# A change to a kernel

A Trainium2 kernel in raw Bass. Each change is traced through the code before it is run; then its result is given, and at the end why.

## The inputs

From the reference program:

~~~python
kernel_name = 'mk_gnn_preln_d4_gnn_r16_dd09b7'
~~~

The reference program's inputs, by name, type and shape:

~~~text
x: float32 [6250, 128]
src: int32 [106250]
dst: int32 [106250]
edge_type_500: int32 [106250]
L0_gnn_rel_emb: float32 [500, 128]
L0_gnn_W_neighbor: float32 [128, 128]
L0_gnn_loop_weight: float32 [128, 128]
L1_gnn_W_in: float32 [128, 256]
L1_gnn_b_in: float32 [256]
L1_gnn_router_W: float32 [3, 512, 8]
L1_gnn_router_b: float32 [3, 8]
L1_gnn_weak_W: float32 [3, 4, 256, 256]
L1_gnn_weak_b: float32 [3, 4, 256]
L1_gnn_strong_W1: float32 [3, 4, 256, 512]
L1_gnn_strong_b1: float32 [3, 4, 512]
L1_gnn_strong_W2: float32 [3, 4, 512, 256]
L1_gnn_strong_b2: float32 [3, 4, 256]
L1_gnn_conf_W: float32 [3, 256, 1]
L1_gnn_conf_b: float32 [3, 1]
L1_gnn_W_out: float32 [256, 128]
L1_gnn_b_out: float32 [128]
L2_gnn_W1: float32 [128, 128]
L2_gnn_b1: float32 [128]
L2_gnn_W2: float32 [128, 1]
L2_gnn_b2: float32 [1]
L2_gnn_W4: float32 [128, 128]
L2_gnn_b4: float32 [128]
L3_gnn_Wl: float32 [3, 128, 128]
L3_gnn_bl: float32 [3, 128]
L3_gnn_Wr: float32 [3, 128, 128]
~~~

## The kernel

This version passes the check below. Parts that the changes do not touch are left out, as marked.

~~~python
import concourse.bass as bass
from concourse import mybir
from contextlib import ExitStack, contextmanager
N = 6250
E = 106250
D = 128
H = 256
RELS = 500
NE = 8
NW = 4
P = 128
GROUP = 4
# ... lines 13 to 24 left out
ROW = GROUP * P
# ... lines 26 to 34 left out
REL_BLOCKS = -(-RELS // P)
# ... lines 36 to 40 left out
CHUNKS = 7
BLOCKS_PER_CHUNK = NODE_BLOCKS // CHUNKS
HALF_COLS = BLOCKS_PER_CHUNK * P // 2
# ... lines 44 to 58 left out
FIRST_BLOCKS = 4
# ... lines 60 to 64 left out
FP = mybir.dt.float32
F16 = mybir.dt.float16
B16 = mybir.dt.bfloat16
PARTS = 3
# ... lines 69 to 92 left out
        self.eng, self.sem, self.n = eng, sem, 0
# ... lines 94 to 99 left out
        self.sem, self.names = sem, names.split()
# ... lines 101 to 108 left out
    def done(self, name, ins, wait=False):
        assert self.mine.names[self.next] == name, (self.mine.names[self.next], name)
        self.next += 1
        ins.then_inc(self.mine.sem, 1)
        if wait:
            self.need(self.mine, name)
# ... lines 115 to 120 left out
def gnn_kernel(nc, t, out):
    ctx = ExitStack()
    with ctx:
# ... lines 124 to 132 left out
        def sbuf(name, shape, dt=FP):
            uses[0] += 1
            return nc.sbuf_tensor(f"{name}_{uses[0]}", shape, dt)
# ... lines 136 to 160 left out
        iota_row0 = sb("iota_row0", [P, P])
        iota_row = sb("iota_row", [P, WIN])
        iota_col0 = sb("iota_col0", [P, 1])
# ... lines 164 to 175 left out
        big = wide.enter_context(nc.sbuf_tensor("big", [P, 2, 10288], FP))
# ... lines 177 to 181 left out
        def setup():
            with ExitStack() as tmp:
# ... lines 184 to 205 left out
                rest = (E - whole) // ROW
# ... lines 207 to 209 left out
                with phase(nc, bank, "zeroed", "loaded", "filled", "pool_own", "consts", "own_s", "masked",
# ... lines 211 to 214 left out
                    def _(sp):
# ... lines 216 to 218 left out
                        sp.dma_start(irow[1][:, cols:TCOLS], vecs[1][E - ROW:E].rearrange("(o j) -> o j", o=1)
                                     .to_broadcast((P, ROW))).then_inc(filled, 16)
# ... lines 221 to 270 left out
                    def _(dve):
# ... lines 272 to 312 left out
                        nc.vector.tensor_tensor(last_col, last_col, iota_col0[0:NB, :], ALU.subtract).then_inc(asked, 1)
# ... lines 314 to 369 left out
        def edge_pass(table, width, work, edge_net=None, prologue=None):
            n_sums = width // D
            rounds = nc.values_load(more[0:1, 0:1], min_val=0, max_val=NPAD // WIN) + 1
            with ExitStack() as tmp:
# ... lines 374 to 397 left out
                def programs(block, sems, loop):
# ... lines 399 to 470 left out
                    def _(act):
# ... lines 472 to 487 left out
                        def tile(i, k):
                            g, q = divmod(k, GROUP)
                            if edge_net and q == 0:
# ... lines 491 to 496 left out
                                nc.scalar.activation(weight[:, g % 2, :], dot[:, g % 2, :], ACT.Sigmoid,
                                                     bias=b2).then_inc(sem["weight_done"], 1)
# ... lines 499 to 514 left out
                    def _(dve):
# ... lines 516 to 519 left out
                        def one_hots(i, h):
# ... lines 521 to 527 left out
                            nc.vector.tensor_tensor(onehot[:, h, :, :], places, cols, ALU.is_equal).then_inc(onehot_ready, 1)
# ... lines 529 to 659 left out
        class Work:
# ... lines 661 to 708 left out
            def fold_dve(self, dve):
# ... lines 710 to 731 left out
            def cut_dve(self, m, x, left, cut):
                m.done("cut0", nc.vector.tensor_copy(cut[0], x), wait=True)
                m.done("left", nc.vector.tensor_tensor(left, x, cut[0], ALU.subtract), wait=True)
                m.done("cut1", nc.vector.tensor_copy(cut[1], left), wait=True)
# ... lines 736 to 756 left out
        class Layer0(Work):
            PE = "agg_w deg_col h_t h_wl"
            ACT = "sums_in cleared deg_root norm_root h_row"
            DVE = ("deg_sb deg1 recip rdeg norm scaled_agg h_t_sb joined new_x "
# ... lines 761 to 763 left out
            def buffers(self, tmp):
                s = {n: tmp.enter_context(sbuf(n, [P, w])) for n, w in
                     (("h", D), ("x", D), ("agg", P), ("deg", P), ("ht", P), ("u", D), ("col", 4),
                      ("st", 12), ("h2", D), ("left", D))}
                s["cut"] = tmp.enter_context(sbuf("cut", [P, PARTS, D], B16))
                p = {n: tmp.enter_context(psum(n, [P, 512])) for n in ("pa", "pb", "pc")}
                return s, p
            def on_sp(self, sp, m, i, b, added):
                s, _ = self.b
                self.loads(m, [(s["h"][:, :], rows_of(rows128[0], b)), (s["x"][:, :], rows_of(x_first, b))])
                m.need(self.dve, "rdeg")
# ... lines 775 to 783 left out
            def on_act(self, act, m, i, b, added):
# ... lines 785 to 794 left out
                m.done("deg_root", nc.scalar.activation(s["col"][:, 2:3], s["col"][:, 1:2], ACT.Sqrt))
                yield 7
                yield from self.norm_act(m, s["x"][:, :], s["st"], s["h2"][:, :], 8)
            def on_dve(self, dve, m, i, b, added):
                s, p = self.b
                col = s["col"]
# ... lines 801 to 803 left out
                m.done("deg1", nc.vector.tensor_scalar(col[:, 1:2], p["pb"][:, P:P + 1], 1.0, None, ALU.max), wait=True)
                m.done("recip", nc.vector.reciprocal(col[:, 0:1], col[:, 1:2]), wait=True)
                m.done("rdeg", nc.vector.scalar_tensor_tensor(out=node_rdeg[:, bass.ds(b, 1)], in0=node_deg[:, bass.ds(b, 1)],
                                                              scalar=1.0, in1=col[:, 0:1], op0=ALU.min, op1=ALU.mult))
                yield 4
                m.need(self.act, "deg_root")
                m.done("norm", nc.vector.reciprocal(col[:, 3:4], col[:, 2:3]), wait=True)
                m.need(self.pe, "agg_w")
                m.done("scaled_agg", nc.vector.tensor_scalar(s["u"][:, :], p["pb"][:, 0:D], col[:, 3:4], None, ALU.mult))
# ... lines 813 to 824 left out
                self.cut_dve(m, s["h2"][:, :], s["left"][:, :], [s["cut"][:, c, :] for c in range(PARTS)])
# ... lines 826 to 838 left out
        class Layer1(Work):
            LATE = True
            LOADS = 3
            ROUTED = "logits"
            ROUTE = "agg biased0 logits_sb top topi topf diff neg_conf biased1 plus1 recips gate0 gate1 pick0 pick1 gates "
            PE = "h_t weak0 logits weak1 up0 up1 down0 up2 down1 up3"
# ... lines 845 to 851 left out
            def buffers(self, tmp):
                s = {n: tmp.enter_context(sbuf(n, sh)) for n, sh in
                     (("h", [P, H]), ("ht", [P, 2, P]), ("agg", [P, 2, P]), ("rdeg", [P, P]), ("lg", [P, NE + 1]),
                      ("top", [P, 8]), ("topf", [P, 2]), ("col", [P, 8]), ("ecol", [P, 2]), ("g1", [P, NE]),
                      ("g2", [P, NE]), ("gate", [P, NE]), ("weak", [P, NW, H]), ("strong", [P, 2, 4, P]),
                      ("row", [P, H]), ("left", [P, H]))}
                s["topi"] = tmp.enter_context(sbuf("topi", [P, 8], U32))
                s["hp"] = tmp.enter_context(sbuf("hp", [P, PARTS * H], B16))
                s["cut"] = tmp.enter_context(sbuf("cut", [P, PARTS * H], B16))
                p = {"hid": tmp.enter_context(psum("hid", [P, 3, 512])), "y": tmp.enter_context(psum("y", [P, 2, 512])),
# ... lines 862 to 864 left out
            def on_sp(self, sp, m, i, b, added):
                s, _ = self.b
                m.need_before(self.dve, "mix0")
                self.loads(m, [(s["h"][:, :], rows_of(rows256[self.cur], b)), (s["rdeg"][:, :], bcast_vec(rdeg_dram[bass.ds(b * P, P)])),
                               (s["hp"][:, :], rows_of(parts256[self.cur], b))])
                yield RING
            def route_act(self, act, m, b):
# ... lines 872 to 886 left out
                m.done("exps", nc.scalar.activation(s["ecol"][:, :], s["col"][:, 0:2], ACT.Exp))
# ... lines 888 to 894 left out
            def relu_strong(self, m, e):
# ... lines 896 to 901 left out
                bank_at = (2, 0, 1, 2)[e]
                for j in range(4):
                    ins = nc.scalar.activation(s["strong"][:, e % 2, j, :], p["hid"][:, bank_at, j * P:(j + 1) * P],
                                               ACT.Relu, bias=self.w["s1_b"][:, e, j:j + 1])
# ... lines 906 to 911 left out
            def mix(self, m, name, out, expert, e, so_far):
                m.done(name, nc.vector.scalar_tensor_tensor(out=out, in0=expert, scalar=self.b[0]["gate"][:, e:e + 1],
                                                            in1=so_far, op0=ALU.mult, op1=ALU.add), wait=True)
            def aggregate(self, m, b):
                s = self.b[0]
                m.done("agg", nc.vector.tensor_tensor(s["agg"][:, :, :], acc[:, :, bass.ds(b * P, P)],
                                                      s["rdeg"][:, :].unsqueeze(1).to_broadcast([P, 2, P]), ALU.mult))
# ... lines 919 to 922 left out
            def route_dve(self, dve, m, b, added):
                s, p = self.b
                col = s["col"]
# ... lines 926 to 933 left out
                def biased(q):
                    m.need(self.pe, f"weak{q}")
                    m.done(f"biased{q}", nc.vector.tensor_tensor(
                        s["weak"][:, 2 * q:2 * q + 2, :], p["hid"][:, q, :].rearrange("p (e f) -> p e f", f=H),
# ... lines 938 to 941 left out
                lg = s["lg"][:, 0:NE]
                m.done("logits_sb", nc.vector.tensor_tensor(s["lg"][:, :], p["route"][:, 0:NE + 1],
# ... lines 944 to 949 left out
                m.done("diff", nc.vector.tensor_tensor(col[:, 0:1], s["top"][:, 1:2], s["top"][:, 0:1], ALU.subtract))
                m.done("neg_conf", nc.vector.tensor_scalar(col[:, 1:2], s["lg"][:, NE:NE + 1], -1.0, None, ALU.mult))
# ... lines 952 to 955 left out
                m.done("plus1", nc.vector.tensor_scalar(col[:, 2:4], s["ecol"][:, :], 1.0, None, ALU.add), wait=True)
                m.done("recips", nc.vector.reciprocal(col[:, 4:6], col[:, 2:4]), wait=True)
                m.done("gate0", nc.vector.tensor_tensor(col[:, 6:7], col[:, 4:5], col[:, 5:6], ALU.mult), wait=True)
                m.done("gate1", nc.vector.tensor_tensor(col[:, 7:8], col[:, 6:7], s["ecol"][:, 0:1], ALU.mult), wait=True)
                m.done("pick0", nc.vector.tensor_scalar(s["g1"][:, :], iota_row0[:, 0:NE], s["topf"][:, 0:1], col[:, 6:7],
                                                        ALU.is_equal, ALU.mult))
                m.done("pick1", nc.vector.tensor_scalar(s["g2"][:, :], iota_row0[:, 0:NE], s["topf"][:, 1:2], col[:, 7:8],
                                                        ALU.is_equal, ALU.mult), wait=True)
                m.done("gates", nc.vector.tensor_tensor(s["gate"][:, :], s["g1"][:, :], s["g2"][:, :], ALU.add), wait=True)
            def on_dve(self, dve, m, i, b, added):
                s, p = self.b
                row = s["row"][:, :]
# ... lines 968 to 970 left out
                for e in range(NW):
                    self.mix(m, f"down_b{e}", row, self.w["down_b"][:, e, :], NW + e, row if e else s["h"][:, :])
                m.need(self.act, "relu_w0")
                self.mix(m, "mix0", row, s["weak"][:, 0, :], 0, row)
                self.mix(m, "mix1", row, s["weak"][:, 1, :], 1, row)
                yield 8
                m.need(self.act, "relu_w1")
                self.mix(m, "mix2", row, s["weak"][:, 2, :], 2, row)
                self.mix(m, "mix3", row, s["weak"][:, 3, :], 3, row)
                yield 10
                m.need(self.pe, "down0")
                self.mix(m, "mix4", row, p["y"][:, 0, 0:H], NW, row)
                yield 13
                m.need(self.pe, "down1")
                self.mix(m, "mix5", row, p["y"][:, 1, 0:H], NW + 1, row)
# ... lines 986 to 991 left out
            def up(self, m, e):
# ... lines 993 to 997 left out
                bank_at = (2, 0, 1, 2)[e]
                for j in range(4):
                    for k in range(2):
                        ins = nc.tensor.matmul(p["hid"][:, bank_at, j * P:(j + 1) * P], w["s1"][:, k, e, j * P:(j + 1) * P],
                                               s["agg"][:, k, :], start=(k == 0), stop=(k == 1))
                m.done(f"up{e}", ins)
            def route_pe(self, pe, m, routed):
# ... lines 1005 to 1017 left out
                def weak(q):
                    m.need_before(self.act, f"relu{q + 1}")
                    hid = p["hid"][:, q, :]
                    for k in range(2):
                        ins = nc.tensor.matmul(hid, s["agg"][:, k, :],
# ... lines 1023 to 1032 left out
                for k in range(4):
                    ins = nc.tensor.matmul(p["route"][:, 0:NE + 1], cols[k], w["router"][:, k, :], start=(k == 0),
                                           stop=(k == 3))
                m.done("logits", ins)
# ... lines 1037 to 1066 left out
            def late_sp(self, sp, m, i, b):
                s, _ = self.b
                m.need(self.dve2, "next_row")
                self.stored(m, [(rows_of(rows256[self.nxt], b), s["row"][:, :])])
# ... lines 1071 to 1082 left out
            def late_dve(self, dve, m, i, b):
                s, p = self.b
                row = s["row"][:, :]
                yield 1
                m.need(self.pe2, "down2")
                self.mix(m, "mix6", row, p["y"][:, 0, 0:H], NW + 2, row)
                yield 2
                m.need(self.pe2, "down3")
                self.mix(m, "next_row", row, p["y"][:, 1, 0:H], NW + 3, row)
                self.cut_dve(m, row, s["left"][:, :], [s["cut"][:, c * H:(c + 1) * H] for c in range(PARTS)])
# ... lines 1093 to 1101 stand in the diff
            PE = "h_t weak0 logits h_in weak1 up0 up1 down0 up2 down1 up3"
            DVE = ROUTE + "down_b0 down_b1 down_b2 down_b3 mix0 mix1 mix2 mix3 mix4 mix5"
            def __init__(self, nxt, w, w_in, b_in):
                super().__init__(None, nxt, w)
                self.w_in, self.b_in = w_in, b_in
            def buffers(self, tmp):
# ... lines 1108 to 1125 stand in the diff
                p["route"] = p["misc"][:, 0:H]
                return s, p
            def raw(self, n, a):
                w = self.w
                if n < 2:
                    return w["weak"][:, a, 2 * n:2 * n + 2, :].rearrange("p e f -> p (e f)")
                return w["s1"][:, a, n - 2, :]
            def fold_pe(self, pe):
                s, p, w = *self.b, self.w
                one = [0]
                def done(ins):
                    ins.then_inc(self.sem["fold_pe"], 1)
                def weights(n):
                    if n >= 3:
                        pe.wait_ge(self.sem["fold_act"], n - 1)
                    for a in range(2):
                        ins = nc.tensor.matmul(p["hid"][:, n % 3, :], w["turned_in"][:, a, :], self.raw(n, a),
                                               start=(a == 0), stop=(a == 1))
                    done(ins)
                def biases(n):
# ... lines 1146 to 1152 stand in the diff
                    nc.tensor.transpose(p["misc"][:, a * P:(a + 1) * P], self.w_in[:, a * P:(a + 1) * P], ident[:, :])
                for a in range(2):
                    ins = nc.tensor.transpose(p["misc"][:, (2 + a) * P:(3 + a) * P], self.b_in[:, a * P:(a + 1) * P], ident[:, :])
                done(ins)
                pe.wait_ge(self.sem["fold_act"], 1)
# ... lines 1158 to 1161 left out
                yield 14
                pe.wait_ge(self.sem["small_loaded"], w["small"])
                for to, lhs, at in ((0, 0, 0), (16, 0, 2), (32, 2, 0)):
                    for a in range(2):
                        ins = nc.tensor.matmul(p["misc"][:, to:to + NE + 1], w["turned_in"][:, lhs + a, :], w["router"][:, at + a, :],
# ... lines 1167 to 1173 stand in the diff
                s, p, w = *self.b, self.w
                act.wait_ge(self.sem["fold_pe"], 1)
                nc.scalar.copy(w["turned_in"], p["misc"].rearrange("p (a j) -> p a j", j=P)).then_inc(self.sem["fold_act"], 1)
                for n in range(2 + NW):
                    yield 2 + 2 * n
                    act.wait_ge(self.sem["fold_pe"], 2 * n + 2)
                    to = w["weak_in"][:, 2 * n:2 * n + 2, :].rearrange("p e f -> p (e f)") if n < 2 else w["s1_in"][:, n - 2, :]
                    nc.scalar.copy(to, p["hid"][:, n % 3, :]).then_inc(self.sem["fold_act"], 1)
# ... lines 1182 to 1190 stand in the diff
                    own(nc.vector.tensor_copy(piece, value))
                    own(nc.vector.scalar_tensor_tensor(out=rest, in0=piece, scalar=s["above0"][:, :], in1=value,
                                                       op0=ALU.mult, op1=ALU.add))
                    own(nc.vector.tensor_copy(piece, rest))
                    own(nc.vector.scalar_tensor_tensor(out=rest, in0=piece, scalar=s["above1"][:, :], in1=rest,
                                                       op0=ALU.mult, op1=ALU.add))
                    nc.vector.tensor_copy(s["bias"][:, at:at + n], rest).then_inc(self.sem["fold_dve"], 1)
                dve.sem_inc(self.sem["fold_dve"], 1)
# ... lines 1199 to 1211 stand in the diff
            def on_sp(self, sp, m, i, b, added):
                s, _ = self.b
                m.need_before(self.dve, "logits_sb")
                self.loads(m, [(s["rdeg"][:, :], bcast_vec(rdeg_dram[bass.ds(b * P, P)])), (s["hp"][:, :], rows_of(parts128[1], b))])
                yield RING
            def route_act(self, act, m, b):
# ... lines 1218 to 1230 left out
                m.done("exps", nc.scalar.activation(s["ecol"][:, :], s["col"][:, 0:2], ACT.Exp))
                self.relu_weak(m, 1)
                if self.in_pass:
                    act.wait_ge(self.sem["small_loaded"], self.w["small"])
# ... lines 1235 to 1241 stand in the diff
                m.done("h_sum", nc.vector.tensor_tensor(s["h"][:, :], p["misc"][:, H:2 * H], self.b_in, ALU.add))
            def router_bias(self, dve):
                if self.in_pass:
                    self.folded(dve)
                return self.w["router_b_in"][:, :]
            def up(self, m, e):
                s, p, w = *self.b, self.w
                if e in (0, 3):
                    m.need_before(self.act, "relu3") if e == 0 else m.need(self.act, "relu0")
# ... lines 1251 to 1260 stand in the diff
                m.done(f"up{e}", ins)
            def route_pe(self, pe, m, routed):
                s, p = self.b
                w = self.w
# ... lines 1265 to 1268 left out
                for c in range(PARTS):
                    ins = nc.tensor.matmul(p["misc"][:, 0:P], s["hp"][:, c * D:(c + 1) * D], w["ident16"],
                                           start=(c == 0), stop=(c == PARTS - 1))
                m.done("h_t", ins)
# ... lines 1273 to 1279 stand in the diff
                                                        start=False, stop=True))
                m.need(self.dve, "has_edges")
                weak_bias(0)
                weak_bias(1)
                weak(0)
# ... lines 1285 to 1291 stand in the diff
                weak(1)
        class Layer1Out(Layer1):
            FOLDS = NW + 1
            PE = "h_t weak0 logits weak1 up0 up1 down0 up2 row_t down1 up3 h_out"
            ACT = "cleared h_t_sb relu_w0 exps relu_w1 relu0 relu1 relu2 row_t_sb relu3"
# ... lines 1297 to 1309 left out
            def fold_banks(self, n):
                return self.b[1]["hid" if n % 2 == 0 else "y"]
            def fold_pe(self, pe):
# ... lines 1313 to 1321 left out
                def product(n):
                    pe.wait_ge(self.sem["fold_act"], n + 1)
                    if n:
                        pe.wait_ge(self.sem["fold_dve"], n)
                    for k in range(4):
                        for a in range(2):
                            ins = nc.tensor.matmul(p["hid"][:, 2, k * D:(k + 1) * D], w["turned"][:, n % 2, a, k * P:(k + 1) * P],
# ... lines 1329 to 1350 left out
            def fold_dve(self, dve):
                w = self.w
                for n in range(self.FOLDS):
                    yield 7 + 2 * n
                    dve.wait_ge(self.sem["fold_pe"], 2 * n + 3 if n < NW else 2 * NW + 2)
                    made = self.b[1]["hid"][:, 2, :].rearrange("p (k d) -> p k d", d=D)
                    nc.vector.tensor_copy(w["down_b_out"] if n == NW else w["s2_out"][:, :, n, :], made
                                          ).then_inc(self.sem["fold_dve"], 1)
            def folded(self, eng):
                eng.wait_ge(self.sem["fold_dve"], self.FOLDS)
# ... lines 1361 to 1371 left out
            def on_dve(self, dve, m, i, b, added):
                s, p = self.b
                row, part = s["row"][:, :], s["part"][:, :]
# ... lines 1375 to 1378 left out
                self.mix(m, "mix0", row, s["weak"][:, 0, :], 0, s["h"][:, :])
                self.mix(m, "mix1", row, s["weak"][:, 1, :], 1, row)
                yield 8
                m.need(self.act, "relu_w1")
                self.mix(m, "mix2", row, s["weak"][:, 2, :], 2, row)
                self.mix(m, "mix3", row, s["weak"][:, 3, :], 3, row)
# ... lines 1385 to 1404 left out
            def on_pe(self, pe, m, i, b, added):
# ... lines 1406 to 1424 left out
                for a in range(2):
                    ins = nc.tensor.transpose(p["misc"][:, a * P:(a + 1) * P], s["row"][:, a * P:(a + 1) * P], ident[:, :])
# ... lines 1427 to 1468 left out
            def late_act(self, act, m, i, b):
# ... lines 1470 to 1475 left out
                m.done("h_row", nc.scalar.activation(s["hn"][:, :], s["x"][:, :], ACT.Relu, bias=s["st"][:, 11:12],
# ... lines 1477 to 1480 left out
            def late_dve(self, dve, m, i, b):
# ... lines 1482 to 1505 left out
                self.cut_dve(m, s["u"][:, :], s["left"][:, 0:D], [s["cut"][:, c * D:(c + 1) * D] for c in range(PARTS)])
                m.done("next_h", nc.vector.tensor_copy(s["yh"][:, D:H], s["hn"][:, :]))
        class Layer2(Work):
# ... lines 1509 to 1514 left out
            def buffers(self, tmp):
                s = {n: tmp.enter_context(sbuf(n, [P, w])) for n, w in
                     (("h", D), ("x", D), ("agg", P), ("wsum", P), ("ht", P), ("u", D), ("v", D), ("col", 1),
# ... lines 1518 to 1540 left out
            def on_dve(self, dve, m, i, b, added):
# ... lines 1542 to 1544 left out
                m.done("w_sb", nc.vector.tensor_copy(s["col"][:, :], p["pb"][:, P:P + 1]))
# ... lines 1546 to 1549 left out
                m.done("part0", nc.vector.scalar_tensor_tensor(out=s["u"][:, :], in0=s["h"][:, :], scalar=s["col"][:, :],
# ... lines 1551 to 1570 left out
        def edge_codes(block_base, column_of, places, begin, wn, wl, embp):
# ... lines 1572 to 1575 left out
            with ExitStack() as tmp:
# ... lines 1577 to 1582 left out
                f1, f2 = (big[:, 0, NB * D + k * TCOLS:NB * D + (k + 1) * TCOLS] for k in range(2))
                gmax = part("gmax", [P, fine])
                gmax2 = part("gmax2", [P, fine, 2], F16)
                small = big[:, 1, 0:fine * TINY_BLOCKS // 2].bitcast(B16).rearrange("p (g b) -> p g b", b=TINY_BLOCKS)
                blocks = part("blocks", [P, TINY_BLOCKS], F16)
                wide = part("wide", [P, NODE_BLOCKS * TINY])
                one_col = part("one_col", [P, 1], B16)
# ... lines 1590 to 1592 left out
                emb, left = (big[:, 0, at:at + REL_BLOCKS * D].rearrange("p (m d) -> p m d", d=D)
                             for at in (NB * D + 2 * TCOLS, NB * D + 2 * TCOLS + REL_BLOCKS * D))
                with phase(nc, bank, "own_s", "consts", "shifted", "masked", "compared", "counted", "coded", "spilled",
# ... lines 1596 to 1599 left out
                    def _(pool):
# ... lines 1601 to 1611 left out
                        for a in range(SETS):
                            last = nc.gpsimd.affine_select(
                                out=db[:, a * ROW:(a + 1) * ROW], in_=db[:, a * ROW:(a + 1) * ROW],
                                compare_op=ALU.is_ge, fill=float(2 * TINY_BLOCKS), base=E - 1 - a * P * ROW,
# ... lines 1616 to 1618 left out
                    def _(dve):
                        own = Chain(dve, own_s)
                        def low(field, value):
                            own(nc.vector.tensor_scalar(int1[:, :], value, P - 1, None, ALU.bitwise_and))
                            own(nc.vector.tensor_copy(code16[:, :, 2 * field:2 * field + 4],
                                                      int1[:, :].unsqueeze(2).to_broadcast([P, TCOLS, 4])))
                        def high(out, value):
                            own(nc.vector.tensor_scalar(int1[:, :], value, P.bit_length() - 1, None, ALU.logical_shift_right))
# ... lines 1627 to 1643 left out
                        nc.vector.tensor_tensor(small.rearrange("p g (b t) -> p g b t", t=2),
                                                gmax2[:, :, :].unsqueeze(2).to_broadcast([P, fine, TINY_BLOCKS // 2, 2]),
                                                blocks[:, :].rearrange("p (b t) -> p b t", t=2).unsqueeze(1)
                                                .to_broadcast([P, fine, TINY_BLOCKS // 2, 2]), ALU.is_lt).then_inc(compared, 1)
# ... lines 1648 to 1675 left out
                    def _(sp):
# ... lines 1677 to 1690 left out
                        for dst in spare16:
                            sp.dma_start(dst, zeros[:, 0:P // 2].bitcast(B16)).then_inc(stored, 16)
# ... lines 1693 to 1709 left out
        def first_layer(block_base, column_of, places, begin, embp, wn, wl):
# ... lines 1711 to 1720 left out
            with ExitStack() as tmp:
# ... lines 1722 to 1747 left out
                left = spare[:, 0:4 * D].rearrange("p (b d) -> p b d", d=D)
# ... lines 1749 to 1751 left out
                col = part("col", [P, 7, 4])
# ... lines 1753 to 1760 left out
                with phase(nc, bank, *names) as (block, sems):
# ... lines 1762 to 1766 left out
                    by_dve = Results(sem["dve_result"], "deg_sb deg1 recip rdeg norm scaled joined new_x "
# ... lines 1768 to 1772 left out
                    def chunk(q):
# ... lines 1774 to 1790 left out
                    def _(sp):
# ... lines 1792 to 1799 left out
                        def load_rows(h):
                            bs = blocks_of(h)
                            nodes = slice(bs[0] * P, (bs[-1] + 1) * P)
                            if h:
                                sp.wait_ge(by_dve.sem, by_dve.at("left", h - 1))
# ... lines 1805 to 1811 left out
                        def store(h):
# ... lines 1813 to 1816 left out
                            sp.wait_ge(by_dve.sem, by_dve.at("rdeg", h))
# ... lines 1818 to 1832 left out
                        def norm():
                            for q in range(parts):
# ... lines 1835 to 1837 left out
                                sp.dma_start(rows128[0][nodes, :].rearrange("(b p) d -> p b d", p=P),
                                             h_nodes[:, chunk(q), :]).then_inc(stored, 16)
                                sp.wait_ge(third, q + 1)
                                sp.dma_start(parts128[0][nodes, :].rearrange("(b p) d -> p b d", p=P),
                                             parts_in[:, chunk(q), :, :].rearrange("p b c d -> p b (c d)")).then_inc(stored, 16)
# ... lines 1843 to 1858 left out
                    def _(pool):
                        flat_acc = acc[:, :, :].rearrange("p a n -> p (a n)")
                        pool.wait_ge(multiplied, halves)
                        pool.wait_ge(sem["adj_out1"], CHUNKS * 16)
# ... lines 1863 to 1867 left out
                    def _(dve):
                        def window(w):
                            b, n = divmod(w, BATCH)
                            r = b % HELD
                            if n == 0:
# ... lines 1873 to 1879 left out
                                nc.vector.tensor_copy(pairs_of[:, b % 2, :, 8:10], held[:, r, :, :, 4].rearrange("p n l -> p (n l)")
                                                      .unsqueeze(2).to_broadcast([P, BATCH * LANES, 2])).then_inc(localised, 1)
# ... lines 1882 to 1893 left out
                        def layer(h):
# ... lines 1895 to 1906 left out
                            m.done("rdeg", nc.vector.scalar_tensor_tensor(
                                out=node_rdeg[:, blk], in0=node_deg[:, blk], scalar=1.0, in1=node_rdeg[:, blk],
                                op0=ALU.min, op1=ALU.mult))
# ... lines 1910 to 1915 left out
                            m.done("scaled", nc.vector.tensor_tensor(
                                u[:, 0:nb, :], even_ps[:, 0:nb * D].rearrange("p (b d) -> p b d", d=D),
                                norm.unsqueeze(2).to_broadcast([P, nb, D]), ALU.mult), wait=True)
# ... lines 1919 to 1944 left out
                            m.done("left", nc.vector.tensor_tensor(left[:, 0:nb, :], h2[:, 0:nb, :], cut[:, 0:nb, 0, :],
                                                                   ALU.subtract))
# ... lines 1947 to 1951 left out
                        def norm():
# ... lines 1953 to 1975 left out
                            for q in range(parts):
# ... lines 1977 to 1982 left out
                                nc.vector.tensor_tensor(parts_in[:, chunk(q), 2, :], r_nodes[:, chunk(q), :],
                                                        parts_in[:, chunk(q), 1, :], ALU.subtract).then_inc(third, 1)
# ... lines 1985 to 2108 left out
                    def _(act):
# ... lines 2110 to 2167 left out
                        def norm():
# ... lines 2169 to 2173 left out
                            for q in range(parts):
# ... lines 2175 to 2180 left out
                                nc.scalar.copy(parts_in[:, chunk(q), 0, :], h_nodes[:, chunk(q), :]).then_inc(first, 1)
                                yield 12 + 3 * q
                                act.wait_ge(remained, q + 1)
                                nc.scalar.copy(parts_in[:, chunk(q), 1, :], r_nodes[:, chunk(q), :]).then_inc(second, 1)
# ... lines 2185 to 2194 left out
                        for s in range(2):
                            act.wait_ge(sem[f"adj_out{s}"], CHUNKS * 16)
# ... lines 2197 to 2199 left out
        def far_sums(table, tmp, relations=None, ahead=(), rows_in=()):
# ... lines 2201 to 2207 left out
            with ExitStack() as own:
                sums = own.enter_context(psum("far_ps", [P, 512]))
                rounds = nc.values_load(far[0:1, 0:1], min_val=1, max_val=NPAD // WIN + 1)
                with nc.Fori(0, rounds):
                    with phase(nc, bank, "idx_ready", "hot_ready", "summed", "added", "fetched", pool_dmas=gathered) as (block, sems):
# ... lines 2213 to 2251 left out
                        def _(dve):
# ... lines 2253 to 2256 left out
                            with dve.Fori(0, steps(dve)) as i:
# ... lines 2258 to 2260 left out
                                nc.vector.tensor_tensor(hot[:, :, :], places, cols, ALU.is_equal).then_inc(hot_ready, 1)
# ... lines 2262 to 2330 left out
        def dense_pass(l, w3, bufs):
# ... lines 2332 to 2334 left out
            agg, sq, xt, r, row, waste = (bufs[n] for n in ("agg", "sq", "xt", "r", "row", "waste"))
# ... lines 2336 to 2351 left out
            with ExitStack() as tmp:
                ps, beside_ps = bufs["ps"], bufs["beside_ps"]
                xt_ps, xw_ps, aw_ps, sq_ps = (tmp.enter_context(psum(n, [P, 512])) for n in ("xt_ps", "xw_ps", "aw_ps", "sq_ps"))
                with phase(nc, bank, *names) as (block, sems):
# ... lines 2356 to 2439 left out
                    def _(act):
# ... lines 2441 to 2467 left out
                        def leave(h):
# ... lines 2469 to 2473 left out
                            act.dma_start(table[nodes, :].rearrange("(b p) d -> p b d", p=P),
                                          row[:, h % 2, 0:len(bs), :]).then_inc(sem[f"stored{h % 2}"], 16)
                            if not last_layer and h < halves - 1:
                                for j, b in enumerate(bs):
                                    squares(row[:, h % 2, j, :], norms[:, (l + 1) % 2, b:b + 1], b, sem["next_sq"], waste[:, 1, :])
# ... lines 2479 to 2481 left out
                        if l:
                            for j, b in enumerate(last_blocks):
                                squares(row[:, 1, j, :], norms[:, l % 2, b:b + 1], j, sem["x_sq"], waste[:, 0, :])
# ... lines 2485 to 2631 left out
        def counted_pass(work, prologue, staged, rows_ring):
# ... lines 2633 to 2656 left out
            with ExitStack() as tmp:
# ... lines 2658 to 2664 left out
                with phase(nc, bank, *names) as (block, sems):
# ... lines 2666 to 2764 left out
                    def _(pe):
                        def sums_of(i, j):
# ... lines 2767 to 2769 left out
                            for m in range(lo, hi):
# ... lines 2771 to 2782 left out
                                col = (b % per - (FIRST_BLOCKS if second else 0)) * HALF_COLS
# ... lines 2784 to 2791 left out
        def far_rows(table, acc0, tmp, early, beside=None, weights=None):
# ... lines 2793 to 2795 left out
            if weights:
                w3, raw, nrm, identr = weights
            with ExitStack() as own:
# ... lines 2799 to 2802 left out
                with nc.Fori(0, rounds):
                    with phase(nc, bank, "idx_ready", "hot_ready", "summed", "added", "early_in", "raw_in", "bias_in", "turned",
# ... lines 2805 to 2807 left out
                        def _(sp):
                            if weights:
                                for l in range(3):
                                    sp.dma_start(raw[:, l, 0, :], t["L3_gnn_Wl"][l, :, :]).then_inc(raw_in, 16)
                                    sp.dma_start(raw[:, l, 1, :], t["L3_gnn_Wr"][l, :, :]).then_inc(raw_in, 16)
# ... lines 2813 to 2840 left out
                        def _(dve):
                            with dve.Fori(0, steps(dve)) as i:
# ... lines 2843 to 2845 left out
                                nc.vector.tensor_tensor(hot[:, :, :], places, cols, ALU.is_equal).then_inc(hot_ready, 1)
# ... lines 2847 to 2874 left out
        def dense_layers(lay):
            def own(name, shape, dt=FP):
                return lay.enter_context(sbuf(name, shape, dt))
# ... lines 2878 to 2909 left out
            for l in range(3):
                with ExitStack() as tmp:
                    if l == 0:
                        raw = tmp.enter_context(sbuf("raw", [P, 3, 2, D]))[:, :, :, :]
# ... lines 2914 to 2924 left out
        router = big[:, 1, 9856:9856 + 4 * (NE + 1)].rearrange("p (k e) -> p k e", k=4)
# ... lines 2926 to 3050 left out
~~~

## The check

Each version is built for the chip and then run in the instruction-level simulator with its race detector on. The run must end, and the outputs must be finite and agree with the reference within bounds. A version can fail by a data race, a semaphore race, a deadlock, NaN or inf, wrong values, a read of memory that it has not written, or a refusal by the build. The simulator fills memory that was never written with NaN and refuses most reads of bytes that still belong to an earlier tile. The race detector takes semaphore waits and drains, with what follows from them, as order. Queue order serves between TensorE's matmuls and transposes, except in the row-tile case below; on another engine it does not order a compute instruction's write after an earlier compute instruction's read, whatever the distance. It also counts as data races, when nothing orders them, two engines on one PSUM bank and 32-partition quadrant, reads included; two matmuls from different row tiles of one tiling mode into one bank and quadrant; and two Pool instructions in which different Q7 cores both read or both write the same 16 partitions, the cores being counted from each operand's start partition. A wait on an engine's compute instruction covers its earlier compute instructions. Most reads of SBUF or PSUM bytes last written under another tensor's name are refused, padding included.

## Change 1, to the kernel above

~~~diff
--- before.py
+++ after.py
@@ -1093,9 +1093,11 @@
         class Layer1In(Layer1):
             LOADS = 2
             ROUTED = "h_in"
+            CHUNKS = 2 * H // P
+            ROWS = PARTS * CHUNKS
             FOLD_ACT = 1 + 2 + NW
             FOLD_DVE = 1 + 1 + 2 + NW
-            S1_AT, WEAK_AT, ROUTER_AT = 0, NW * 2 * H, NW * 3 * H
+            S1_AT, WEAK_AT, ROUTER_AT = 0, NW * P, NW * P + NW * H
             BIASES = ROUTER_AT + NE + 1
             ROUTE = ("agg has_edges biased0 logits_sb top topi topf diff neg_conf h_sum biased1 plus1 recips gate0 gate1 "
                      "pick0 pick1 gates ")
@@ -1108,18 +1110,18 @@
                 s = {n: tmp.enter_context(sbuf(n, sh)) for n, sh in
                      (("h", [P, H]), ("ht", [P, P]), ("agg", [P, P]), ("rdeg", [P, P]), ("lg", [P, NE + 1]),
                       ("top", [P, 8]), ("topf", [P, 2]), ("col", [P, 8]), ("ecol", [P, 2]), ("g1", [P, NE]),
-                      ("g2", [P, NE]), ("gate", [P, NE]), ("row", [P, H]), ("left", [P, H]), ("above0", [PARTS, 1]),
-                      ("above1", [PARTS, 1]))}
+                      ("g2", [P, NE]), ("gate", [P, NE]), ("row", [P, H]), ("left", [P, H]), ("above0", [self.ROWS, 1]),
+                      ("above1", [self.ROWS, 1]), ("chunk", [self.ROWS, 1]), ("pick", [self.ROWS, self.CHUNKS]))}
                 at = NW * H
                 s["weak"] = big[:, 1, 0:at].rearrange("p (e f) -> p e f", e=NW)
                 s["strong"] = big[:, 1, at:at + 8 * P].rearrange("p (a k j) -> p a k j", a=2, k=4)
                 at += 8 * P
-                s["rest"] = big[0:PARTS, 1, at:at + 2 * H]
-                s["piece"] = big[0:PARTS, 1, at + 2 * H:at + 3 * H].bitcast(B16)
-                s["bias"] = big[0:PARTS, 1, at + 3 * H:at + 3 * H + -(-self.BIASES // 2)].bitcast(B16)[:, 0:self.BIASES]
+                s["rest"] = big[0:self.ROWS, 1, at:at + 2 * H]
+                s["piece"] = big[0:self.ROWS, 1, at + 2 * H:at + 3 * H].bitcast(B16)
+                s["bias"] = big[0:self.ROWS, 1, at + 3 * H:at + 3 * H + -(-self.BIASES // 2)].bitcast(B16)[:, 0:self.BIASES]
                 s["topi"] = tmp.enter_context(sbuf("topi", [P, 8], U32))
                 s["hp"] = tmp.enter_context(sbuf("hp", [P, PARTS * D], B16))
-                s["has"] = tmp.enter_context(sbuf("has", [PARTS, P], B16))
+                s["has"] = tmp.enter_context(sbuf("has", [self.ROWS, self.CHUNKS, P], B16))
                 s["cut"] = tmp.enter_context(sbuf("cut", [P, PARTS * H], B16))
                 p = {"hid": tmp.enter_context(psum("hid", [P, 3, 512])), "y": tmp.enter_context(psum("y", [P, 2, 512])),
                      "misc": tmp.enter_context(psum("misc", [P, 512]))}
@@ -1146,7 +1148,7 @@
                     if n >= 2:
                         pe.wait_ge(self.sem["fold_dve"], n)
                     for a in range(2):
-                        ins = nc.tensor.matmul(p["y"][0:PARTS, n % 2, :], w["turned_in"][:, 2 + a, 0:PARTS], self.raw(n, a),
+                        ins = nc.tensor.matmul(p["y"][0:self.ROWS, n % 2, :], w["turned_in"][:, 2 + a, 0:self.ROWS], self.raw(n, a),
                                                start=(a == 0), stop=(a == 1))
                     done(ins)
                 for a in range(2):
@@ -1167,7 +1169,7 @@
                                                start=(a == 0), stop=(a == 1))
                 pe.wait_ge(self.sem["fold_dve"], 2 + NW)
                 for a in range(2):
-                    ins = nc.tensor.matmul(p["y"][0:PARTS, 0, 0:NE + 1], w["turned_in"][:, 2 + a, 0:PARTS], w["router"][:, 2 + a, :],
+                    ins = nc.tensor.matmul(p["y"][0:self.ROWS, 0, 0:NE + 1], w["turned_in"][:, 2 + a, 0:self.ROWS], w["router"][:, 2 + a, :],
                                            start=(a == 0), stop=(a == 1))
                 done(ins)
             def fold_act(self, act):
@@ -1182,9 +1184,21 @@
             def fold_dve(self, dve):
                 s, p, w = *self.b, self.w
                 own = Chain(dve, self.sem["fold_own"])
-                col = iota_col0[0:PARTS, :]
-                own(nc.vector.tensor_scalar(s["above0"][:, :], col, 1.0, -1.0, ALU.is_ge, ALU.mult))
-                own(nc.vector.tensor_scalar(s["above1"][:, :], col, 2.0, -1.0, ALU.is_ge, ALU.mult))
+                col, chunk = iota_col0[0:self.ROWS, :], s["chunk"][:, :]
+                own(nc.vector.tensor_scalar(s["above0"][:, :], col, float(self.CHUNKS), -1.0, ALU.is_ge, ALU.mult))
+                own(nc.vector.tensor_scalar(s["above1"][:, :], col, 2.0 * self.CHUNKS, -1.0, ALU.is_ge, ALU.mult))
+                own(nc.vector.scalar_tensor_tensor(out=chunk, in0=s["above0"][:, :], scalar=float(self.CHUNKS), in1=col,
+                                                   op0=ALU.mult, op1=ALU.add))
+                own(nc.vector.scalar_tensor_tensor(out=chunk, in0=s["above1"][:, :], scalar=float(self.CHUNKS), in1=chunk,
+                                                   op0=ALU.mult, op1=ALU.add))
+                own(nc.vector.tensor_scalar(s["pick"][:, :], iota_row0[0:self.ROWS, 0:self.CHUNKS], chunk, None, ALU.is_equal))
+                def own_chunk(value):
+                    picked = s["rest"][:, 2 * H - P:2 * H]
+                    own(nc.vector.tensor_scalar(picked, value[:, 0:P], s["pick"][:, 0:1], None, ALU.mult))
+                    for j in range(1, self.CHUNKS):
+                        own(nc.vector.scalar_tensor_tensor(out=picked, in0=value[:, j * P:(j + 1) * P], scalar=s["pick"][:, j:j + 1],
+                                                           in1=picked, op0=ALU.mult, op1=ALU.add))
+                    return picked
                 def cut_rows(value, at):
                     n = value.shape[1]
                     piece, rest = s["piece"][:, 0:n], s["rest"][:, 0:n]
@@ -1199,13 +1213,17 @@
                 for n in range(2 + NW):
                     yield 2 + 2 * n
                     dve.wait_ge(self.sem["fold_pe"], 2 * n + 3)
-                    cut_rows(p["y"][0:PARTS, n % 2, :], (self.WEAK_AT if n < 2 else self.S1_AT - 4 * H) + n * 2 * H)
+                    bias = p["y"][0:self.ROWS, n % 2, :]
+                    if n < 2:
+                        cut_rows(bias, self.WEAK_AT + n * 2 * H)
+                    else:
+                        cut_rows(own_chunk(bias), self.S1_AT + (n - 2) * P)
                 yield 15
                 dve.wait_ge(self.sem["fold_pe"], 2 * (2 + NW) + 2)
                 dve.wait_ge(self.sem["small_loaded"], w["small"])
                 own(nc.vector.tensor_copy(w["router_in"][:, :, :], p["misc"][:, 0:32].rearrange("p (t j) -> p t j", t=2)[:, :, 0:NE + 1]))
                 own(nc.vector.tensor_tensor(w["router_b_in"][:, :], p["misc"][:, 32:32 + NE + 1], w["router_b"][:, :], ALU.add))
-                cut_rows(p["y"][0:PARTS, 0, 0:NE + 1], self.ROUTER_AT)
+                cut_rows(p["y"][0:self.ROWS, 0, 0:NE + 1], self.ROUTER_AT)
             def folded(self, eng):
                 eng.wait_ge(self.sem["fold_act"], self.FOLD_ACT)
                 eng.wait_ge(self.sem["fold_dve"], self.FOLD_DVE)
@@ -1235,7 +1253,10 @@
             def aggregate(self, m, b):
                 s = self.b[0]
                 m.done("agg", nc.vector.tensor_tensor(s["agg"][:, :], acc[:, 0, bass.ds(b * P, P)], s["rdeg"][:, :], ALU.mult))
-                m.done("has_edges", nc.vector.tensor_scalar(s["has"][:, :], s["rdeg"][0:PARTS, :], 0.0, None, ALU.is_gt))
+                m.done("has_edges", nc.vector.scalar_tensor_tensor(
+                    out=s["has"][:, :, :], in0=s["rdeg"][0:self.ROWS, :].unsqueeze(1).to_broadcast([self.ROWS, self.CHUNKS, P]),
+                    scalar=0.0, in1=s["pick"][:, :].unsqueeze(2).to_broadcast([self.ROWS, self.CHUNKS, P]),
+                    op0=ALU.is_gt, op1=ALU.mult))
             def before_gates(self, dve, m):
                 s, p = self.b
                 m.need(self.pe, "h_in")
@@ -1251,10 +1272,9 @@
                 else:
                     m.need(self.dve, f"biased{e - 1}")
                 bank_at = (2, 0, 1, 2)[e]
-                for j in range(4):
-                    at = self.S1_AT + e * 2 * H + j * P
-                    nc.tensor.matmul(p["hid"][:, bank_at, j * P:(j + 1) * P], s["bias"][:, at:at + P], s["has"][:, :],
-                                     start=(j == 0), stop=False, skip_group_check=True)
+                at = self.S1_AT + e * P
+                nc.tensor.matmul(p["hid"][:, bank_at, :], s["bias"][:, at:at + P],
+                                 s["has"][:, :, :].rearrange("p a j -> p (a j)"), start=True, stop=False, skip_group_check=True)
                 for j in range(4):
                     ins = nc.tensor.matmul(p["hid"][:, bank_at, j * P:(j + 1) * P], w["s1_in"][:, e, j * P:(j + 1) * P],
                                            s["agg"][:, :], start=False, stop=True, skip_group_check=True)
@@ -1273,7 +1293,7 @@
                 def weak_bias(q):
                     m.need_before(self.act, f"relu{q + 1}")
                     at = self.WEAK_AT + q * 2 * H
-                    nc.tensor.matmul(p["hid"][:, q, :], s["has"][:, :], s["bias"][:, at:at + 2 * H], start=True, stop=False)
+                    nc.tensor.matmul(p["hid"][:, q, :], s["has"][:, 0, :], s["bias"][:, at:at + 2 * H], start=True, stop=False)
                 def weak(q):
                     m.done(f"weak{q}", nc.tensor.matmul(p["hid"][:, q, :], s["agg"][:, :],
                                                         w["weak_in"][:, 2 * q:2 * q + 2, :].rearrange("p e f -> p (e f)"),
@@ -1285,7 +1305,7 @@
                 yield 3
                 m.need(self.act, "h_t_sb")
                 logits = p["misc"][:, 0:NE + 1]
-                nc.tensor.matmul(logits, s["has"][:, :], s["bias"][:, self.ROUTER_AT:self.BIASES], start=True, stop=False)
+                nc.tensor.matmul(logits, s["has"][:, 0, :], s["bias"][:, self.ROUTER_AT:self.BIASES], start=True, stop=False)
                 nc.tensor.matmul(logits, s["ht"][:, :], w["router_in"][:, 0, :], start=False, stop=False)
                 m.done("logits", nc.tensor.matmul(logits, s["agg"][:, :], w["router_in"][:, 1, :], start=False, stop=True))
                 m.done("h_in", nc.tensor.matmul(p["misc"][:, H:2 * H], s["ht"][:, :], self.w_in, start=True, stop=True))
~~~

### Trace

1. Hunks in order.
- Constants: `CHUNKS = 2 * H // P` = 4, `ROWS = PARTS * CHUNKS` = 12, `WEAK_AT` = 512, `ROUTER_AT` = 512 + 1024 = 1536, `BIASES` = 1545.
- `buffers`: `above0`/`above1` [12,1], new `chunk` [12,1] and `pick` [12,4]; `rest`, `piece`, `bias` on 12 partitions of `big`; `has` [12,4,128] bf16.
- `fold_pe`: bias and router-bias matmuls write 12 rows of `y`.
- `fold_dve` head: new thresholds, `chunk`, `pick`, and `own_chunk`, which writes `rest[:, 384:512]`.
- `fold_dve` loop: n < 2 cuts 512 columns; n ≥ 2 cuts the 128 columns that `own_chunk` returns.
- `aggregate`: `has` made by one `scalar_tensor_tensor`.
- `up`: four bias matmuls of 128 columns become one of 512.
- `weak_bias` and the router bias read `has[:, 0, :]`.

2. Are the row factors right? For row r, `above0` is -1 from r = 4 and `above1` is -1 from r = 8. `chunk` = r + 4·above0 + 4·above1: rows 0, 5 and 11 give 0, 1 and 3. So `pick[r, j]` is 1 exactly where j = r mod 4. Every step goes through `own`, and `pick` is written in full from `iota_row0[0:12, 0:4]` under its own name. The factors are right.

3. Is the splitting into pieces right? In `cut_rows`, rows 0-3 keep the value, rows 4-7 subtract the first bf16 piece, and rows 8-11 subtract both. Row 4c + j therefore holds piece c. For weak and router biases, `has[:, 0, :]` is nonzero in rows 0, 4 and 8, which adds three pieces once. For `up`, column block a takes rows a, a+4 and a+8, whose `bias[:, e*128:...]` holds chunk a. The [128, 512] product is the intended one.

4. Is the new `up` matmul legal? lhsT is [12,128] bf16 and rhs [12,512] bf16; the output is 512 fp32 columns, one 2 KiB bank. `start=True` clears that bank, and all 512 columns get their bits. The four following matmuls use `start=False` and add, in TensorE issue order. The Trainium skill's PSUM page allows 512 columns in one bank and states this per-bank clear. No later `start` falls in the group.

5. Are 12 identical rows available in `turned_in[:, 2 + a, 0:12]`? The printed transposes turn `self.b_in[:, a*P:(a+1)*P]` into full 128-column blocks, and `h_sum` adds `self.b_in` to an all-partition operand, so `b_in` carries one row per partition. Columns 3-11 are written by the same transposes, and `nc.scalar.copy(w["turned_in"], ...)` moves them all.

6. Do the offsets in `bias` fit? S1 pieces go to (n-2)·128 = 0, 128, 256, 384, ending at 512. Weak pieces go to 512 and 1024, ending at 1536; the router's nine columns end at 1545. The area shrinks from 3081 to 1545 elements. In `big`, `rest` is 2048:2560, `piece` 2560:2816, and `bias` starts at 2816. Those columns were already set aside; only partitions 3-11 are new. Another user of just those partitions is not visible in the printed lines.

7. Are the operands of the new DVE instructions legal? `own_chunk` reads one PSUM tensor (`value`), one SBUF tensor (`picked`) and a [12,1] pointer scalar, all from partition 0. The `has_edges` instruction has two SBUF inputs starting at partition 0, broadcast to [12,4,128], and a bf16 SBUF output. These are within the VectorE rules.

8. Does `pick` outlive the fold? It is made with `tmp` in `buffers`, as the fold's `self.b` is. Whether `self.b` serves all later blocks lies in omitted lines; nothing printed shows a second allocation.

9. Is the semaphore arithmetic still right? `dve.sem_inc` gives `fold_dve` = 1. Six calls of `cut_rows` take it to 7 and the router call to 8 = `FOLD_DVE`. `own_chunk` uses only `own`. PE's `pe.wait_ge(self.sem["fold_dve"], n)` protects `y`: biases(2) waits for 2, reached by cut 0's final copy, the reader chain of bank 0.

10. Does `own_chunk` overlap older accesses of `rest`? Trips:
- n = 0: `cut_rows` works on `rest[:, 0:512]`; its last instruction, `nc.vector.tensor_copy(s["bias"][:, at:at + n], rest)`, increments only `fold_dve`, with no DVE wait.
- n = 1: the first write is `own(nc.vector.tensor_copy(piece, value))`. Its wait covers the earlier copy before `rest` is rewritten. The trip ends with another unwaited copy, reading `rest[:, 0:512]` and taking `fold_dve` to 3.
- n = 2: `own_chunk` comes first, and its first instruction writes `rest[:, 384:512]`, bytes that copy reads. The `own` wait comes after this write is issued, since `own` takes an already built instruction.

11. Does `dve.wait_ge(self.sem["fold_pe"], 2 * n + 3)` close that? For n = 2 it waits for 7, which biases(2) posts. PE had waited for `fold_dve` ≥ 2, meaning the `sem_inc` and cut 0's copy. Cut 1's copy makes 3, which PE needs only for biases(3), with `fold_pe` = 9. The weights steps wait on `fold_act`, and the printed `fold_act` waits only on `fold_pe`. So no printed chain leads from cut 1's copy to this write.

12. Does queue order close it? Under the check, queue order on engines other than TensorE does not order a compute instruction's write after an earlier compute instruction's read. Between the two instructions stands `yield 2 + 2 * n`, where other DVE work may be interleaved. That work is left out; a wait there on a later DVE compute instruction would cover the copy. No printed line shows one.

13. Do later trips repeat this? At n = 3, 4 and 5 the preceding final copy reads only `rest[:, 0:128]`, disjoint from 384:512. The old `picked` was read by `own`ed instructions. The router trip starts with `piece`. At n = 2 itself, cutting `rest[:, 0:128]` comes after waited instructions. The hazard is the single passage from weak to strong biases.

14. Weighing: arithmetic, shapes, banks and counts hold. The one fault found is the unordered overwrite of `rest[:, 384:512]` at n = 2 against cut 1's last read. It depends on omitted interleaved work supplying no wait. `pick`'s lifetime is a smaller uncertainty. The forecast is a data race on SBUF reported at that write, with moderate confidence.

Verdict before the run: it fails with a data race (chance of passing: 39 in 100).

### Result

The version failed with a data race.

~~~text
RaceCondition: Single-core race (core 0)
WRITE(big) without proper synchronization with prior op READ(big) which is DVE instruction #2246, but this WRITE is only synchronized with DVE instructions through #2245.
Prior Instruction I-21727 : DVE TensorCopy wait:S[signal16]>=13 out=[dt.bfloat16@big_set+27232:[[41152, 12], [1, 512]]] in=[dt.float32@big_set+12336:[[20576, 12], [1, 512]]]  update:S[signal15]++1
Current Instruction I-21732 : DVE TensorScalarPtr wait:S[signal13]>=7 out=[dt.float32@big_set+12720:[[20576, 12], [1, 128]]] in=[dt.float32@y_104_set:[[1024, 12], [1, 128]], dt.float32@pick_98_set:[[4, 12], [1, 1]]] op0=AluOpType.mult reverse0=False op1=AluOpType.bypass reverse1=False apply_transpose=False is_tensor_scalar_addr=False is_scalar_tensor_tensor=False is_tensor_tensor_scan=False negate_second_output=False  update:S[signal16]++1
~~~

## Trying a fix

Step 10 found it. The prior read, from `big_set+12336` (10288 + 2048), is cut 1's unwaited copy #2246 of `rest`. The write at 12720, 384 further, is the first of `own_chunk` at n = 2. A repair must make DVE wait for `fold_dve` 3 first.

~~~diff
--- before.py
+++ after.py
@@ -1218,4 +1218,5 @@
                         cut_rows(bias, self.WEAK_AT + n * 2 * H)
                     else:
+                        dve.wait_ge(self.sem["fold_dve"], n + 1)
                         cut_rows(own_chunk(bias), self.S1_AT + (n - 2) * P)
                 yield 15
~~~

`fold_dve` is 1 after `dve.sem_inc`, 2 after cut 0 and 3 after cut 1, so the wait at n = 2 covers the copy that reads `rest`. Later trips wait for 4, 5 and 6, all posted by earlier DVE instructions, so no deadlock follows, and later increments come after each wait. No total changes. What remains is a hidden fault: another user of partitions 3-11 of `big`, or the lifetime of `pick`. Both seem unlikely. Chance of passing: 90 in 100.

The patched version passed the check.

The run confirms that the wait orders the write under the check; the patched version was not run on a chip. The patch cures the fault and keeps the whole change. "A repair must make DVE wait for `fold_dve` 3 first" is too strong: an `own`ed instruction put before the write would do too. At n = 3, 4 and 5 the wait is not needed, since the preceding copy reads only `rest[:, 0:128]`.

## Why change 1 failed

The deciding rule is the check's: VectorE queue order does not order a compute instruction's write after an earlier compute instruction's read. Before the change each cut began with `own(nc.vector.tensor_copy(piece, value))`, whose wait covered the previous cut's last copy before `rest` was rewritten. Harm on a chip is unclear, and no chip run is shown: the Trainium skill's PSUM page calls the VectorE queue strict FIFO, while its VectorE page measures stale same-engine reads after writes; the case here is a write after a read.

The trace in hindsight. The forecast was right, and steps 10 and 11 decided it. The own count agrees: 5 set-up and 4 + 4 cut increments give the `signal16` value 13 that the copy waits for.

Step 13 has one false detail, harmless here: "The router trip starts with `piece`". Its first instruction is the `own`ed copy into `w["router_in"]`; `piece` comes later.

The result settles step 12's doubt: left-out interleaved work supplies no covering wait. The message does not test step 8, the lifetime of `pick`, nor step 6, other users of the added partitions of `big`. The patched version keeps both unchanged and passed, so neither is a fault under the check.

To carry over. When a new step writes a scratch buffer ahead of the instruction whose wait used to cover the last reader, check that some wait or an explicit drain before the new write covers that reader: a wait does so by the value that the reader posts or, for a compute reader, by the completion of a later compute instruction on the same engine.
